# A change to a kernel

A Trainium2 kernel in raw Bass. Each change is traced through the code before it is run; then its result is given, and at the end why.

## The inputs

From the reference program:

~~~python
kernel_name = 'mk_seq_postln_d1_jaxref_r4_ac0502'
_drawn_inputs = setup_inputs
def setup_inputs(seed: int=0):
    np.random.seed(seed)
    _w = jnp.asarray
    def _L0_attn_setup():
        import jax, jax.numpy as jnp
        import numpy as np
        B, L, D, H = (4, 1024, 256, 16)
        LN_EPS = 1e-05
        def _gated_delta_rule(q, k, v, lam, beta, d):
            def step(S, inp):
                k_t, v_t, q_t = inp
                S = lam * S
                u = beta * (v_t - jnp.einsum('kv,k->v', S, k_t))
                S = S + k_t[:, None] * u[None, :]
                o = jnp.einsum('kv,k->v', S, q_t)
                return (S, o)
            def scan_one(k_h, v_h, q_h):
                S0 = jnp.zeros((d, d), dtype=q.dtype)
                _, o = jax.lax.scan(step, S0, (k_h, v_h, q_h))
                return o
            return jax.vmap(scan_one)(k, v, q)
        key = jax.random.key(seed)
        k0, k1 = jax.random.split(key, 2)
        x = jax.random.normal(k0, (B, L, D), dtype=jnp.float32)
        W = jax.random.normal(k1, (D, D), dtype=jnp.float32) / jnp.sqrt(D).astype(jnp.float32)
        ln_gamma = jnp.ones((D,), dtype=jnp.float32)
        ln_beta = jnp.zeros((D,), dtype=jnp.float32)
        eta = jnp.asarray(0.01, dtype=jnp.float32)
        lam_logit = jnp.asarray(np.log(0.99) - np.log(0.01), dtype=jnp.float32)
        return {'x': x, 'W': W, 'ln_gamma': ln_gamma, 'ln_beta': ln_beta, 'eta': eta, 'lam_logit': lam_logit}
    _L0_attn_in = _L0_attn_setup()
    def _L0_ffn_setup():
        import jax, jax.numpy as jnp
        import numpy as np
        DIM = 256
        HIDDEN = 768
        SCALE = 1.0 / 127.0
        def _dequant(w_int, dtype):
            return w_int.astype(dtype) * jnp.asarray(SCALE, dtype)
        key = jax.random.key(seed)
        k_x, k_g, k_u, k_d = jax.random.split(key, 4)
        x = jax.random.normal(k_x, (4, 512, DIM), dtype=jnp.float32)
        w_gate = jax.random.randint(k_g, (HIDDEN, DIM), -127, 128, dtype=jnp.int32)
        w_up = jax.random.randint(k_u, (HIDDEN, DIM), -127, 128, dtype=jnp.int32)
        w_down = jax.random.randint(k_d, (DIM, HIDDEN), -127, 128, dtype=jnp.int32)
        return {'x': x, 'w_gate': w_gate, 'w_up': w_up, 'w_down': w_down}
    _L0_ffn_in = _L0_ffn_setup()
    _d = {'L0_attn_x': _L0_attn_in['x'], 'L0_attn_W': _L0_attn_in['W'], 'L0_attn_ln_gamma': _L0_attn_in['ln_gamma'], 'L0_attn_ln_beta': _L0_attn_in['ln_beta'], 'L0_attn_eta': _L0_attn_in['eta'], 'L0_attn_lam_logit': _L0_attn_in['lam_logit'], 'L0_ffn_w_gate': _L0_ffn_in['w_gate'], 'L0_ffn_w_up': _L0_ffn_in['w_up'], 'L0_ffn_w_down': _L0_ffn_in['w_down']}
    _x0 = _d['L0_attn_x']
    _d['L0_attn_x'] = jax.random.normal(jax.random.fold_in(jax.random.key(seed), 1), (8, 2048, 256), dtype=_x0.dtype)
    del _x0
    return _d
def setup_inputs(seed=0):
    import zlib
    import numpy as np
    out = dict(_drawn_inputs(seed))
    spreads = {'L0_attn_ln_gamma': (1.0, 0.2), 'L0_attn_ln_beta': (0.0, 0.1)}
    factors = {}
    for name, (base, spread) in spreads.items():
        noise = np.random.default_rng([zlib.crc32(name.encode()), seed]).standard_normal(out[name].shape)
        drawn = base * np.exp(spread * noise) if base else spread * noise
        out[name] = jnp.asarray(drawn.astype(out[name].dtype))
    for name, factor in factors.items():
        out[name] = (out[name] * factor).astype(out[name].dtype)
    return out
~~~

## The kernel

This version passes the check below. Parts that the changes do not touch are left out, as marked.

~~~python
from contextlib import ExitStack
import concourse.bass as bass
from concourse import mybir
F32 = mybir.dt.float32
F16 = mybir.dt.float16
I32 = mybir.dt.int32
ALU = mybir.AluOpType
ACT = mybir.ActivationFunctionType
AX = mybir.AxisListType
P = 128
B, L, D = 8, 2048, 256
H, DH = 16, 16
C = P // B
NW = 4
T = NW * C
NS = L // T
TOK = NW * P
HID = 768
NHT = HID // P
LN_EPS = 1e-5
W_SCALE = 1.0 / 127.0
XS = 2048.0
WS = 1024.0
KS = 4096.0
TS = 256.0
RS = 64.0
SS = 1024.0
HS = 0.25
def build(nc, x, W, ln_gamma, ln_beta, eta, lam_logit, w_gate, w_up, w_down, out):
    ctx = ExitStack()
    with ctx:
        def sb(name, shape, dt=F32):
            return ctx.enter_context(nc.sbuf_tensor(name, shape, dt))
        def sem(name):
            return ctx.enter_context(nc.semaphore(name))
        ident = sb("ident", [P, P])
        ident16 = sb("ident16", [P, P], F16)
        w_t = sb("w_t", [P, 2, 2, D], F16)
        wg_t = sb("wg_t", [P, 2, HID], F16)
        wu_t = sb("wu_t", [P, 2, HID], F16)
        wd_t = sb("wd_t", [P, NHT, D], F16)
        gamma = sb("gamma", [P, D])
        lnb = sb("lnb", [P, D])
        sc = sb("sc", [P, 8])
        ETA, LOGIT, OML, LAM, BETA, NBETA, BETAS, BETAR = range(8)
        powers = sb("powers", [P, C + 1])
        rpowers = sb("rpowers", [P, C])
        step_of = sb("step_of", [P, C])
        ctmp = sb("ctmp", [P, 2, C])
        dcol = sb("dcol", [P, 1])
        kcol = sb("kcol", [P, 1])
        nmask = sb("nmask", [P, C, C])
        mhalf = sb("mhalf", [P, NW])
        minus = sb("minus", [P, NW])
        eps = sb("eps", [P, NW])
        epsq = sb("epsq", [P, NW])
        carrier = sb("carrier", [P, 1])
        xa = sb("xa", [P, NW, D])
        k16 = sb("k16", [P, 2, H, DH, 2, 2], F16)
        nb = sb("nb", [P, 2, NW, H])
        xt = sb("xt", [P, 2, 2, B, C, NW], F16)
        E = [sb(f"e{p}", [P, 2, H, B, C, NW], F16) for p in range(2)]
        gs = sb("gs", [P, H, C, NW])
        gh = sb("gh", [P, C, C, NW])
        xb = gh[:, :, :, :].rearrange("p i j n -> p (i j n)").bitcast(F16)\
            .rearrange("p (z h i n) -> p z h i n", z=2, h=H, i=C)
        tt = sb("tt", [P, C, C, NW])
        tmp = gs[:, 0:C - 1, :, :]
        t16 = gs[:, :, :, :].rearrange("p h j n -> p (h j n)").bitcast(F16)\
            .rearrange("p (z j i n) -> p z j i n", z=2, j=C, i=C)
        tb = sb("tb", [P, 2, H, B, C, NW], F16)
        kb = [sb(f"kb{g}", [P, H, B, DH, 2, 2], F16) for g in range(2)]
        v = sb("v", [P, 2, NW, D])
        S = sb("S", [P, D])
        S16 = sb("S16", [P, 2, D], F16)
        R = sb("R", [P, D])
        R16 = sb("R16", [P, 2, D], F16)
        U16 = sb("U16", [P, 2, 2, D], F16)
        bu = sb("bu", [P, D])
        xr = sb("xr", [P, NW, D])
        st1 = sb("st1", [P, NW, 6])
        mv1 = sb("mv1", [P, NW, 2])
        rs1 = sb("rs1", [P, NW])
        nm1 = sb("nm1", [P, NW])
        st2 = sb("st2", [P, NW, 6])
        mv2 = sb("mv2", [P, NW, 2])
        rs2 = sb("rs2", [P, NW])
        nm2 = sb("nm2", [P, NW])
        st3 = sb("st3", [P, NW, 6])
        mv3 = sb("mv3", [P, NW, 2])
        rs3 = sb("rs3", [P, NW])
        nm3 = sb("nm3", [P, NW])
        x1hi = sb("x1hi", [P, 2, TOK], F16)
        x1lo = sb("x1lo", [P, 2, TOK], F16)
        gate = sb("gate", [P, 2, TOK])
        res = gate[:, :, :].rearrange("p k (n d) -> p (k n) d", d=D)
        hhi = sb("hhi", [P, NHT, TOK], F16)
        hlo = sb("hlo", [P, NHT, TOK], F16)
        sq = hhi[:, 0:4, :].rearrange("p t m -> p (t m)").bitcast(F32)\
            .rearrange("p (n d) -> p n d", n=NW)
        pc = ctx.enter_context(nc.psum_tensor("pc", [P, 512], F32))
        pc2 = pc[:, :].rearrange("p (z d) -> p z d", z=2)
        pf = [ctx.enter_context(nc.psum_tensor(f"pf{i}", [P, 512], F32)) for i in range(2)]
        pg = [ctx.enter_context(nc.psum_tensor(f"pg{i}", [P, 512], F32)) for i in range(2)]
        pu = [ctx.enter_context(nc.psum_tensor(f"pu{i}", [P, 512], F32)) for i in range(2)]
        pd = ctx.enter_context(nc.psum_tensor("pd", [P, 512], F32))
        scr_x = nc.dram_tensor("scr_x", [2, P, 2, B, T], F16).ap()
        scr_g = nc.dram_tensor("scr_g", [B, C, H, T], F32).ap()
        scr_t = nc.dram_tensor("scr_t", [B, H, 2, C, T], F16).ap()
        PER = dict(
# ... lines 111 to 116 left out
            kb0=128, kb1=128,
            kp=4, r1=4, r0=4, rh=4, r=4,
            tp=4, u0=4, uh=4, u=4,
            sl=4, sp=4, s1=4, s0=4, sh=4, s=4,
            y0=4, y1=4, y=4,
            xr=64, xrb=1,
            bs1=4, ba1=4, mm1=1, ve1=1, rs1=1, nm1=1, yn=4, yg=1, res=1,
# ... lines 124 to 126 left out
        SEM = {name: sem("s_" + name) for name in PER}
# ... lines 128 to 133 left out
        s_wt = sem("s_wt")
        def n_of(eng, name, q, k=None):
            k = PER[name] if k is None else k
            if k <= 0:
                q, k = q - 1, k + PER[name]
            if isinstance(q, int):
                return q * PER[name] + k if q >= 0 else 0
            return eng.snap(q * PER[name] + k)
        def first_tokens(eng, q):
            return [q * T + n * C if isinstance(q, int) else eng.snap(q * T + n * C) for n in range(NW)]
        PARTS = [(0, 0), (0, 1), (1, 0), (1, 1)]
        PARTS3 = [(half, a, b) for half in range(2) for a, b in PARTS]
        def pe_products(pe, stationary, moving):
            for h in range(H):
                cols = slice(h * DH, (h + 1) * DH)
                for a in range(2):
                    last = pe.matmul(pc2[:, :, cols], stationary(h, a), moving[:, :, cols], start=a == 0, stop=a == 1)
            return last
        def pe_keys_by_state(pe, q, p, w):
            pe.wait_ge(SEM["s"], n_of(pe, "s", q, w))
            pe_products(pe, lambda h, z: E[p][:, z, h, :, :, w].rearrange("p b i -> p (b i)"),
                        S16).then_inc(SEM["kp"], 1)
        def pe_inverse_by_rest(pe, q, w):
            pe.wait_ge(SEM["r"], n_of(pe, "r", q, w + 1))
            if w == 0:
                pe.wait_ge(SEM["tb"], n_of(pe, "tb", q))
            pe_products(pe, lambda h, z: tb[:, z, h, :, :, w].rearrange("p b i -> p (b i)"),
                        R16).then_inc(SEM["tp"], 1)
        def pe_keys_by_update(pe, q, w):
            g = w // 2
            pe.wait_ge(SEM["u"], n_of(pe, "u", q, w + 1))
            if w % 2 == 0:
                pe.wait_ge(SEM[f"kb{g}"], n_of(pe, f"kb{g}", q))
            pe_products(pe, lambda h, z: kb[g][:, h, :, :, z, w % 2].rearrange("p b k -> p (b k)"),
                        U16[:, w % 2]).then_inc(SEM["sp"], 1)
        def pe_gram(pe, q, p, g):
            if g == 0:
# ... lines 171 to 181 left out
        def pe_static_out(pe, q, g):
            pe.wait_ge(SEM["g"], n_of(pe, "g", q, g + 1))
            for n in (2 * g, 2 * g + 1):
                for half, xz, wz in PARTS3:
                    last = pe.matmul(pf[g][:, (n % 2) * D:(n % 2 + 1) * D],
                                     xt[:, half, xz, :, :, n].rearrange("p b i -> p (b i)"),
                                     w_t[:, half, wz, :], start=(half, xz, wz) == PARTS3[0],
                                     stop=(half, xz, wz) == PARTS3[-1])
            last.then_inc(SEM["vp"], 1)
        def pe_transpose_keys(pe, q):
            pe.wait_ge(SEM["xa"], n_of(pe, "xa", q))
            pe.wait_ge(SEM["v"], n_of(pe, "v", q - 1))
            for half in range(2):
                for n in range(NW):
                    last = pe.transpose(pf[half][:, n * P:(n + 1) * P], xa[:, n, half * P:(half + 1) * P], ident[:, :])
                last.then_inc(SEM["xtp"], 1)
        def pe_transpose_x1(pe, q):
            pe.wait_ge(SEM["x1"], n_of(pe, "x1", q))
            pe.wait_ge(SEM["si"], n_of(pe, "si", q - 1))
            for half in range(2):
                for n in range(NW):
                    last = pe.transpose(pg[half][:, n * P:(n + 1) * P], xr[:, n, half * P:(half + 1) * P], ident[:, :])
                last.then_inc(SEM["x1p"], 1)
        def pe_hidden(pe, q, t):
            k = t % 2
            if t == 0:
                pe.wait_ge(SEM["x1l"], n_of(pe, "x1l", q))
                pe.wait_ge(SEM["r2"], n_of(pe, "r2", q - 1))
            if t >= 2:
                pe.wait_ge(SEM["h"], n_of(pe, "h", q, t - 1))
            for bank, wt in ((pg[k], wg_t), (pu[k], wu_t)):
                for half in range(2):
                    for part, xp in enumerate((x1hi, x1lo)):
                        last = pe.matmul(bank[:, :], wt[:, half, t * P:(t + 1) * P], xp[:, half, :],
                                         start=half + part == 0, stop=half + part == 2)
            last.then_inc(SEM["gu"], 1)
        def pe_down(pe, q, g, tiles):
            bank = (pd, pu[0])[g]
            pe.wait_ge(SEM["hl"], n_of(pe, "hl", q, tiles[-1] + 1))
            if tiles[0] == 0 and g == 1:
                pe.wait_ge(SEM["h"], n_of(pe, "h", q, NHT - 1))
            for n in (2 * g, 2 * g + 1):
                for t in tiles:
                    for part, hp in enumerate((hhi, hlo)):
                        last = pe.matmul(bank[:, (n % 2) * D:(n % 2 + 1) * D], hp[:, t, n * P:(n + 1) * P],
                                         wd_t[:, t, :], start=n % 2 + t + part == 0, stop=n % 2 + t + part == NHT + 1)
            if tiles[-1] == NHT - 1:
                last.then_inc(SEM["dn"], 1)
        def pe_step(pe, s, p, chain=True, front=True, early=True, post=True, tail=True):
            f, a, o_, t_ = s + 1, s + 2, s - 1, s - 2
            if chain:
# ... lines 233 to 243 left out
            if chain:
                pe_keys_by_update(pe, s, 0)
            if front:
                pe_gram(pe, f, 1 - p, 1)
            if chain:
                pe_keys_by_state(pe, s, p, 1)
            if front:
                pe_static_out(pe, f, 0)
            if chain:
                pe_inverse_by_rest(pe, s, 1)
            if front:
                pe_static_out(pe, f, 1)
            if chain:
# ... lines 257 to 267 left out
            if chain:
                pe_keys_by_update(pe, s, 2)
            if post:
                pe_hidden(pe, o_, 2)
            if early:
                pe_transpose_keys(pe, a)
            if chain:
                pe_keys_by_state(pe, s, p, 3)
            if post:
                pe_hidden(pe, o_, 3)
            if chain:
                pe_inverse_by_rest(pe, s, 3)
            if post:
                pe_hidden(pe, o_, 4)
            if chain:
                pe_keys_by_update(pe, s, 3)
            if post:
                pe_hidden(pe, o_, 5)
        def dve_split(dve, q, w, src, scale, dst, hi, lo):
            dve.tensor_scalar(dst[:, 0, :], src, scale, None, ALU.mult).then_inc(SEM[hi], 1)
            dve.wait_ge(SEM[hi], n_of(dve, hi, q, w + 1))
            dve.scalar_tensor_tensor(dst[:, 1, :], src, scale, dst[:, 0, :], ALU.mult, ALU.subtract)\
               .then_inc(SEM[lo], 1)
        def dve_rest(dve, q, p, w):
            dve.wait_ge(SEM["kp"], n_of(dve, "kp", q, w + 1))
            if w % 2 == 0:
                dve.wait_ge(SEM["v"], n_of(dve, "v", q, w // 2 + 1))
            dve.scalar_tensor_tensor(R[:, :], pc[:, 0:D], dcol[:, 0:1], v[:, p, w, :],
                                     ALU.mult, ALU.add).then_inc(SEM["r1"], 1)
            dve.wait_ge(SEM["r1"], n_of(dve, "r1", q, w + 1))
            dve.scalar_tensor_tensor(R[:, :], pc[:, D:2 * D], dcol[:, 0:1], R[:, :],
                                     ALU.mult, ALU.add).then_inc(SEM["r0"], 1)
            dve.wait_ge(SEM["r0"], n_of(dve, "r0", q, w + 1))
            dve_split(dve, q, w, R[:, :], RS, R16, "rh", "r")
        def dve_update(dve, q, w):
            dve.wait_ge(SEM["tp"], n_of(dve, "tp", q, w + 1))
            dve.wait_ge(SEM["y0"], n_of(dve, "y0", q, w - 1))
            dve.tensor_reduce(R[:, :], pc[:, :].rearrange("p (z d) -> p d z", z=2), AX.X, ALU.add)\
               .then_inc(SEM["u0"], 1)
            dve.wait_ge(SEM["u0"], n_of(dve, "u0", q, w + 1))
            dve_split(dve, q, w, R[:, :], 1.0 / TS, U16[:, w % 2], "uh", "u")
        def dve_state(dve, q, w):
            dve.wait_ge(SEM["s0"], n_of(dve, "s0", q, w))
            dve.tensor_scalar(S[:, :], S[:, :], powers[:, C:C + 1], None, ALU.mult).then_inc(SEM["sl"], 1)
            dve.wait_ge(SEM["sp"], n_of(dve, "sp", q, w + 1))
            dve.wait_ge(SEM["sl"], n_of(dve, "sl", q, w + 1))
            dve.scalar_tensor_tensor(S[:, :], pc[:, 0:D], sc[:, BETAS:BETAS + 1], S[:, :],
                                     ALU.mult, ALU.add).then_inc(SEM["s1"], 1)
            dve.wait_ge(SEM["s1"], n_of(dve, "s1", q, w + 1))
            dve.scalar_tensor_tensor(S[:, :], pc[:, D:2 * D], sc[:, BETAS:BETAS + 1], S[:, :],
                                     ALU.mult, ALU.add).then_inc(SEM["s0"], 1)
            dve.wait_ge(SEM["s0"], n_of(dve, "s0", q, w + 1))
            dve_split(dve, q, w, S[:, :], SS, S16, "sh", "s")
        def dve_transpose_keys(dve, q):
            for half in range(2):
                src = pf[half][:, :].rearrange("p (n t) -> p t n", n=NW)
                dst = xt[:, half].rearrange("p z b i n -> p z (b i) n")
                dve.wait_ge(SEM["xth"], n_of(dve, "xth", q, half + 1))
                dve.scalar_tensor_tensor(dst[:, 1], src, KS, dst[:, 0], ALU.mult, ALU.subtract)\
                   .then_inc(SEM["xt"], 1)
        def dve_scale_keys(dve, q):
            for g in range(2):
                src = xa[:, 2 * g:2 * g + 2, :].rearrange("p m c -> p c m")
                dst = k16[:, g].rearrange("p h k z m -> p z (h k) m")
                dve.wait_ge(SEM["k16h"], n_of(dve, "k16h", q, g + 1))
                dve.scalar_tensor_tensor(dst[:, 1], src, kcol[:, 0:1], dst[:, 0], ALU.mult, ALU.subtract)\
                   .then_inc(SEM["k16"], 1)
        def dve_key_norms(dve, q, p):
            dve.wait_ge(SEM["y1"], n_of(dve, "y1", q - 2))
            dve.wait_ge(SEM["sq"], n_of(dve, "sq", q))
            dve.tensor_reduce(nb[:, p, :, :], sq.rearrange("p n (h k) -> p n h k", h=H),
                              AX.X, ALU.add).then_inc(SEM["nr"], 1)
            dve.wait_ge(SEM["nr"], n_of(dve, "nr", q))
            dve.tensor_scalar(nb[:, p, :, :], nb[:, p, :, :], sc[:, BETAR:BETAR + 1], -0.5 / RS,
                              ALU.mult, ALU.add).then_inc(SEM["nb"], 1)
        def dve_mask_gram(dve, q):
            dve.wait_ge(SEM["gh"], n_of(dve, "gh", q))
            dve.tensor_tensor(gh[:, :, :, :], gh[:, :, :, :],
                              nmask[:, :, :, None].to_broadcast([P, C, C, NW]), ALU.mult)\
               .then_inc(SEM["tf"], 1)
        def dve_invert(dve, q, cols):
            for j in cols:
# ... lines 350 to 354 left out
                dve.tensor_tensor(tmp[:, m, 0:C - 1 - j, :],
                                  tt[:, m, j:j + 1, :].to_broadcast([P, j, C - 1 - j, NW]),
                                  gh[:, i, j, :][:, None].to_broadcast([P, j, C - 1 - j, NW]), ALU.mult)\
                   .then_inc(SEM["tf"], 1)
                dve.wait_ge(SEM["tf"], n_of(dve, "tf", q, 2 * j))
                dve.tensor_tensor(tt[:, m, i, :], tt[:, m, i, :], tmp[:, m, 0:C - 1 - j, :], ALU.add)\
                   .then_inc(SEM["tf"], 1)
        def dve_store_inverse(dve, q):
            src = tt[:, :, :, :].rearrange("p j i n -> p (j i n)")
            dst = t16[:, :, :, :, :].rearrange("p z j i n -> p z (j i n)")
            dve.wait_ge(SEM["t16h"], n_of(dve, "t16h", q))
            dve.scalar_tensor_tensor(dst[:, 1], src, TS, dst[:, 0], ALU.mult, ALU.subtract)\
               .then_inc(SEM["t16"], 1)
        def dve_load_residual(dve, q):
            dve.wait_ge(SEM["xr"], n_of(dve, "xr", q))
            dve.tensor_tensor(res, res, lnb[:, None, :].to_broadcast([P, NW, D]), ALU.add)\
               .then_inc(SEM["xrb"], 1)
        def dve_statistics(dve, q, z, src, ready, per, st, mv):
            for n in range(NW):
                if n % per == 0:
                    dve.wait_ge(SEM[ready], n_of(dve, ready, q, n // per + 1))
                dve.bn_stats(st[:, n, :], src[:, n, :]).then_inc(SEM[f"bs{z}"], 1)
            dve.wait_ge(SEM[f"nm{z}"], n_of(dve, f"nm{z}", q - 1))
            dve.wait_ge(SEM[f"bs{z}"], n_of(dve, f"bs{z}", q))
            dve.memset(carrier[:, :], 0.0)
            for n in range(NW):
                dve.bn_aggr(mv[:, n, :], st[:, n, :]).then_inc(SEM[f"ba{z}"], 1)
        def dve_attention_norm(dve, q, p):
            dve.wait_ge(SEM["yg"], n_of(dve, "yg", q))
            dve.wait_ge(SEM["xrb"], n_of(dve, "xrb", q))
            dve.tensor_tensor(res, res, v[:, p], ALU.add).then_inc(SEM["res"], 1)
        def dve_transpose_x1(dve, q):
            for half in range(2):
                dve.wait_ge(SEM["x1h"], n_of(dve, "x1h", q, half + 1))
                dve.scalar_tensor_tensor(x1lo[:, half, :], pg[half][:, :], XS, x1hi[:, half, :],
                                         ALU.mult, ALU.subtract).then_inc(SEM["x1l"], 1)
        def dve_multiply(dve, q, t):
            k = t % 2
            dve.wait_ge(SEM["si"], n_of(dve, "si", q, t + 1))
            dve.scalar_tensor_tensor(gate[:, k, :], pu[k][:, :], W_SCALE * HS / XS, gate[:, k, :],
                                     ALU.mult, ALU.mult).then_inc(SEM["h"], 1)
        def dve_add_ffn(dve, q, g):
            bank = (pd, pu[0])[g]
            dve.wait_ge(SEM["dn"], n_of(dve, "dn", q, g + 1))
            dve.scalar_tensor_tensor(xr[:, 2 * g:2 * g + 2, :], bank[:, :].rearrange("p (n d) -> p n d", n=2),
                                     W_SCALE / HS, xr[:, 2 * g:2 * g + 2, :], ALU.mult, ALU.add)\
               .then_inc(SEM["r2"], 1)
        def dve_step(dve, s, p, chain=True, front=True, early=True, post=True, tail=True):
            f, a, o_, t_ = s + 1, s + 2, s - 1, s - 2
            fp, op = 1 - p, 1 - p
# ... lines 405 to 431 left out
            if post:
                dve_transpose_x1(dve, o_)
            if front:
                dve_mask_gram(dve, f)
            if chain:
                dve_rest(dve, s, p, 2)
            if front:
                dve_invert(dve, f, range(1, 5))
                dve_key_norms(dve, f, fp)
            if chain:
                dve_update(dve, s, 2)
            if post:
                dve_multiply(dve, o_, 0)
            if front:
                dve_invert(dve, f, range(5, 8))
            if chain:
                dve_state(dve, s, 2)
            if post:
                dve_multiply(dve, o_, 1)
            if front:
                dve_invert(dve, f, range(8, 11))
            if early:
                dve_transpose_keys(dve, a)
            if chain:
                dve_rest(dve, s, p, 3)
            if post:
                dve_multiply(dve, o_, 2)
            if front:
                dve_invert(dve, f, range(11, C - 1))
            if chain:
                dve_update(dve, s, 3)
            if front:
                dve_store_inverse(dve, f)
            if post:
                dve_multiply(dve, o_, 3)
            if chain:
                dve_state(dve, s, 3)
            if post:
                dve_multiply(dve, o_, 4)
        def act_activate(act, q):
            act.wait_ge(SEM["xin"], n_of(act, "xin", q))
            act.activation(xa[:, :, :], xa[:, :, :], ACT.Tanh).then_inc(SEM["xa"], 1)
        def act_transpose_keys(act, q):
            for half in range(2):
                src = pf[half][:, :].rearrange("p (n t) -> p t n", n=NW)
                dst = xt[:, half].rearrange("p z b i n -> p z (b i) n")
                act.wait_ge(SEM["xtp"], n_of(act, "xtp", q, half + 1))
                if half == 0:
                    act.wait_ge(SEM["vp"], n_of(act, "vp", q - 1))
                    act.wait_ge(SEM["xtd"], n_of(act, "xtd", q - 1))
                act.activation(dst[:, 0], src, ACT.Copy, scale=KS).then_inc(SEM["xth"], 1)
        def act_scale_keys(act, q):
            act.wait_ge(SEM["kb0"], n_of(act, "kb0", q - 1))
            act.wait_ge(SEM["kb1"], n_of(act, "kb1", q - 1))
            for g in range(2):
                src = xa[:, 2 * g:2 * g + 2, :].rearrange("p m c -> p c m")
                dst = k16[:, g].rearrange("p h k z m -> p z (h k) m")
                act.activation(dst[:, 0], src, ACT.Copy, scale=kcol[:, 0:1]).then_inc(SEM["k16h"], 1)
        def act_static_out(act, q, p, g):
            act.wait_ge(SEM["vp"], n_of(act, "vp", q, g + 1))
            if g == 0:
                act.wait_ge(SEM["res"], n_of(act, "res", q - 2))
                act.wait_ge(SEM["out"], n_of(act, "out", q - 3))
            act.activation(v[:, p, 2 * g:2 * g + 2, :], pf[g][:, :].rearrange("p (n d) -> p n d", n=2),
                           ACT.Copy, scale=1.0 / (KS * WS)).then_inc(SEM["v"], 1)
        def act_gram(act, q, g):
            act.wait_ge(SEM["gp"], n_of(act, "gp", q, g + 1))
            if g == 0:
                act.wait_ge(SEM["td"], n_of(act, "td", q - 1))
            act.activation(gs[:, :, :, 2 * g:2 * g + 2].rearrange("p h j n -> p (h j) n"),
                           pf[g][:, :].rearrange("p (n c) -> p c n", n=2),
                           ACT.Copy, scale=1.0 / (KS * KS)).then_inc(SEM["g"], 1)
        def act_mask_gram(act, q):
            act.wait_ge(SEM["tf"], n_of(act, "tf", q, 1))
            act.wait_ge(SEM["t16"], n_of(act, "t16", q - 1))
            act.activation(tt[:, :, :, :], gh[:, :, :, :].rearrange("p i j n -> p j i n"), ACT.Copy)\
               .then_inc(SEM["tc"], 1)
        def act_store_inverse(act, q):
            src = tt[:, :, :, :].rearrange("p j i n -> p (j i n)")
            dst = t16[:, :, :, :, :].rearrange("p z j i n -> p z (j i n)")
            act.wait_ge(SEM["tf"], n_of(act, "tf", q))
            act.wait_ge(SEM["t1"], n_of(act, "t1", q))
            act.activation(dst[:, 0], src, ACT.Copy, scale=TS).then_inc(SEM["t16h"], 1)
        def act_normalise(act, q, z, dst, src, nm, rs, name):
            act.wait_ge(SEM[f"nm{z}"], n_of(act, f"nm{z}", q))
            for n in range(NW):
                act.activation(dst[:, n, :], src[:, n, :], ACT.Identity, bias=nm[:, n:n + 1],
                               scale=rs[:, n:n + 1]).then_inc(SEM[name], 1)
        def act_first_norm(act, q):
            act.wait_ge(SEM["o"], n_of(act, "o", q - 1))
            act_normalise(act, q, 2, xr, res, nm2, rs2, "x1")
        def act_last_norm(act, q, p):
            if isinstance(q, int) and q == NS - 1:
                act.wait_ge(SEM["out"], n_of(act, "out", q - 2))
            else:
                act.wait_ge(SEM["res"], n_of(act, "res", q + 1))
            act_normalise(act, q, 3, v[:, 1 - p], xr, nm3, rs3, "o")
        def act_transpose_x1(act, q):
            for half in range(2):
                act.wait_ge(SEM["x1p"], n_of(act, "x1p", q, half + 1))
                if half == 0:
                    act.wait_ge(SEM["gu"], n_of(act, "gu", q - 1))
                act.activation(x1hi[:, half, :], pg[half][:, :], ACT.Copy, scale=XS).then_inc(SEM["x1h"], 1)
        def act_hidden(act, q, t):
            k = t % 2
            act.wait_ge(SEM["gu"], n_of(act, "gu", q, t + 1))
            act.wait_ge(SEM["hl"], n_of(act, "hl", q, t - 1))
            act.activation(gate[:, k, :], pg[k][:, :], ACT.Silu, scale=W_SCALE / XS).then_inc(SEM["si"], 1)
        def act_multiply(act, q, t):
            act.wait_ge(SEM["h"], n_of(act, "h", q, t + 1))
            if t == 0:
                act.wait_ge(SEM["dn"], n_of(act, "dn", q - 1))
                if not (isinstance(q, int) and q + 2 >= NS):
                    act.wait_ge(SEM["nr"], n_of(act, "nr", q + 2))
            act.activation(hhi[:, t, :], gate[:, t % 2, :], ACT.Copy).then_inc(SEM["hh"], 1)
        def act_step(act, s, p, chain=True, front=True, early=True, post=True, tail=True):
            f, a, o_, t_ = s + 1, s + 2, s - 1, s - 2
            fp, op = 1 - p, 1 - p
            if tail:
                act_multiply(act, t_, NHT - 1)
            if post:
                act_normalise(act, o_, 1, v[:, op], v[:, op], nm1, rs1, "yn")
            if front:
                act_gram(act, f, 0)
                act_gram(act, f, 1)
            if tail:
                act_last_norm(act, t_, p)
            if front:
                act_scale_keys(act, f)
            if post:
                act_first_norm(act, o_)
                act_transpose_x1(act, o_)
            if front:
                act_mask_gram(act, f)
                act_static_out(act, f, fp, 0)
                act_static_out(act, f, fp, 1)
            if post:
                act_hidden(act, o_, 0)
                act_multiply(act, o_, 0)
                act_hidden(act, o_, 1)
            if early:
                act_activate(act, a)
            if post:
                act_multiply(act, o_, 1)
                act_hidden(act, o_, 2)
            if early:
                act_transpose_keys(act, a)
            if post:
                act_multiply(act, o_, 2)
                act_hidden(act, o_, 3)
            if front:
                act_store_inverse(act, f)
            if post:
                act_multiply(act, o_, 3)
                act_hidden(act, o_, 4)
                act_multiply(act, o_, 4)
                act_hidden(act, o_, 5)
        def pool_square(pool, q):
            pool.wait_ge(SEM["xa"], n_of(pool, "xa", q))
            pool.wait_ge(SEM["dn"], n_of(pool, "dn", q - 3))
            pool.wait_ge(SEM["nr"], n_of(pool, "nr", q - 1))
            pool.tensor_tensor(sq, xa[:, :, :], xa[:, :, :], ALU.mult).then_inc(SEM["sq"], 1)
        def pool_unit_diagonal(pool, q):
            pool.wait_ge(SEM["tc"], n_of(pool, "tc", q))
            one = powers[:, 0:1, None].to_broadcast([P, C, NW])
            pool.tensor_tensor(tt[:, :, :, :].rearrange("p j i n -> p (j i) n")[:, 0:C * C:C + 1, :],
                               one, one, ALU.mult).then_inc(SEM["t1"], 1)
        def pool_attention_out(pool, q, p, w):
            pool.wait_ge(SEM["u"], n_of(pool, "u", q, w + 1))
            if w == 0:
                pool.wait_ge(SEM["nb"], n_of(pool, "nb", q))
            pool.wait_ge(SEM["y"], n_of(pool, "y", q, w))
            pool.tensor_tensor(bu[:, :], U16[:, w % 2, 0, :], U16[:, w % 2, 1, :], ALU.add)\
                .then_inc(SEM["y0"], 1)
            pool.wait_ge(SEM["y0"], n_of(pool, "y0", q, w + 1))
            pool.tensor_tensor(bu[:, :].rearrange("p (h d) -> p h d", h=H),
                               bu[:, :].rearrange("p (h d) -> p h d", h=H),
                               nb[:, p, w, :, None].to_broadcast([P, H, DH]), ALU.mult)\
                .then_inc(SEM["y1"], 1)
            pool.wait_ge(SEM["y1"], n_of(pool, "y1", q, w + 1))
            pool.tensor_tensor(v[:, p, w, :], v[:, p, w, :], bu[:, :], ALU.add).then_inc(SEM["y"], 1)
        def pool_statistics(pool, q, z, mv, rs, prev, nm, epsilon):
            pool.wait_ge(SEM[f"ba{z}"], n_of(pool, f"ba{z}", q))
            pool.wait_ge(SEM[prev], n_of(pool, prev, q - 1))
            pool.tensor_tensor(nm[:, :], mv[:, :, 0], minus[:, :], ALU.mult).then_inc(SEM[f"mm{z}"], 1)
            pool.tensor_tensor(rs[:, :], mv[:, :, 1], epsilon[:, :], ALU.add).then_inc(SEM[f"ve{z}"], 1)
            pool.wait_ge(SEM[f"ve{z}"], n_of(pool, f"ve{z}", q))
            pool.tensor_tensor(rs[:, :], rs[:, :], mhalf[:, :], ALU.pow).then_inc(SEM[f"rs{z}"], 1)
            pool.wait_ge(SEM[f"mm{z}"], n_of(pool, f"mm{z}", q))
            pool.wait_ge(SEM[f"rs{z}"], n_of(pool, f"rs{z}", q))
            pool.tensor_tensor(nm[:, :], nm[:, :], rs[:, :], ALU.mult).then_inc(SEM[f"nm{z}"], 1)
        def pool_attention_norm(pool, q, p):
            pool.wait_ge(SEM["yn"], n_of(pool, "yn", q))
            pool.tensor_tensor(v[:, p], v[:, p], gamma[:, None, :].to_broadcast([P, NW, D]), ALU.mult)\
                .then_inc(SEM["yg"], 1)
        def pool_multiply(pool, q, t):
            pool.wait_ge(SEM["hh"], n_of(pool, "hh", q, t + 1))
            pool.tensor_tensor(hlo[:, t, :], gate[:, t % 2, :], hhi[:, t, :], ALU.subtract).then_inc(SEM["hl"], 1)
        def pool_step(pool, s, p, chain=True, front=True, early=True, post=True, tail=True):
            f, a, o_, t_ = s + 1, s + 2, s - 1, s - 2
            op = 1 - p
# ... lines 633 to 659 left out
        def sp_load_x(sp, q):
            at = first_tokens(sp, q)
            sp.wait_ge(SEM["xtp"], n_of(sp, "xtp", q - 1))
            sp.sem_inc(s_hop, 1)
            sp.wait_ge(SEM["sq"], n_of(sp, "sq", q - 1))
            sp.sem_inc(s_hop, 1)
            sp.wait_ge(SEM["k16"], n_of(sp, "k16", q - 1))
            for n in range(NW):
                sp.dma_start(xa[:, n, :], x[:, bass.ds(at[n], C), :]).then_inc(SEM["xin"], 16)
        def sp_store_keys(sp, q):
            for half in range(2):
                sp.wait_ge(SEM["xt"], n_of(sp, "xt", q, half + 1))
                sp.sem_inc(s_hop, 1)
                sp.wait_ge(SEM["e"], n_of(sp, "e", q - 1))
                sp.dma_start(scr_x[half], xt[:, half].rearrange("p z b i n -> p z b (i n)"))\
                  .then_inc(SEM["xtd"], 16)
        def sp_spread_keys(sp, q, p):
            src = scr_x.rearrange("f (h k) z b t -> k z (f h) b t", k=DH)
            sp.wait_ge(SEM["xtd"], n_of(sp, "xtd", q))
            sp.sem_inc(s_hop, 1)
            sp.wait_ge(SEM["kp"], n_of(sp, "kp", q - 2))
            for b in range(B):
                for z in range(2):
                    sp.dma_start(E[p][DH * b:DH * (b + 1), z, :, b].rearrange("k h i n -> k h (i n)"),
                                 src[:, z, :, b, :]).then_inc(SEM["e"], 16)
        def sp_spread_packed_keys(sp, q):
            src = scr_x.rearrange("f (h k) z b t -> k z (f h) b t", k=DH)
            sp.wait_ge(SEM["tf"], n_of(sp, "tf", q - 1))
            sp.sem_inc(s_hop, 1)
            sp.wait_ge(SEM["xtd"], n_of(sp, "xtd", q))
            for b in range(B):
                for z in range(2):
                    sp.dma_start(xb[DH * b:DH * (b + 1), z].rearrange("k h i n -> k h (i n)"),
                                 src[:, z, :, b, :]).then_inc(SEM["e"], 16)
        def sp_store_gram(sp, q):
            sp.wait_ge(SEM["g"], n_of(sp, "g", q))
            sp.sem_inc(s_hop, 1)
            sp.wait_ge(SEM["gh"], n_of(sp, "gh", q - 1))
            sp.dma_start(scr_g.rearrange("b i h t -> (b i) (h t)"),
                         gs[:, :, :, :].rearrange("p h j n -> p (h j n)")).then_inc(SEM["gd"], 16)
        def sp_load_gram(sp, q):
            sp.wait_ge(SEM["gd"], n_of(sp, "gd", q))
            sp.sem_inc(s_hop, 1)
            sp.wait_ge(SEM["tf"], n_of(sp, "tf", q - 1))
            for b in range(B):
                sp.dma_start(gh[H * b:H * (b + 1), :, :, :].rearrange("h i j n -> h i (j n)"),
                             scr_g[b].rearrange("i h t -> h i t")).then_inc(SEM["gh"], 16)
        def sp_store_inverse(sp, q):
            sp.wait_ge(SEM["t16"], n_of(sp, "t16", q))
            sp.sem_inc(s_hop, 1)
            sp.wait_ge(SEM["tb"], n_of(sp, "tb", q - 1))
            sp.dma_start(scr_t.rearrange("b h z j t -> (b h) (z j t)"),
                         t16[:, :, :, :, :].rearrange("p z j i n -> p (z j i n)")).then_inc(SEM["td"], 16)
        def sp_load_inverse(sp, q):
            sp.wait_ge(SEM["td"], n_of(sp, "td", q))
            sp.sem_inc(s_hop, 1)
            sp.wait_ge(SEM["tp"], n_of(sp, "tp", q - 1))
            for b in range(B):
                for z in range(2):
                    sp.dma_start(tb[C * b:C * (b + 1), z, :, b].rearrange("j h i n -> j h (i n)"),
                                 scr_t[b, :, z].rearrange("h j t -> j h t")).then_inc(SEM["tb"], 16)
        def sp_load_kb(sp, q, g):
            sp.wait_ge(SEM["k16"], n_of(sp, "k16", q, g + 1))
            sp.sem_inc(s_hop, 1)
            sp.wait_ge(SEM["sp"], n_of(sp, "sp", q - 1, 2 * g + 2))
            for b in range(B):
                rows = slice(C * b, C * (b + 1))
                sp.dma_start(kb[g][rows, :, b].rearrange("i h k z m -> i h (k z m)"),
                             k16[rows, g].rearrange("i h k z m -> i h (k z m)")).then_inc(SEM[f"kb{g}"], 16)
        def sp_load_residual(sp, q):
            at = first_tokens(sp, q)
            sp.wait_ge(SEM["hl"], n_of(sp, "hl", q - 1))
            for n in range(NW):
                sp.dma_start(res[:, n, :], x[:, bass.ds(at[n], C), :]).then_inc(SEM["xr"], 16)
        def sp_store_out(sp, q, p):
            at = first_tokens(sp, q)
            for n in range(NW):
                sp.wait_ge(SEM["o"], n_of(sp, "o", q, n + 1))
                if n == 0:
                    sp.sem_inc(s_hop, 1)
                    sp.wait_ge(SEM["out"], n_of(sp, "out", q - 1))
                sp.dma_start(out[:, bass.ds(at[n], C), :], v[:, 1 - p, n, :]).then_inc(SEM["out"], 16)
        def sp_step(sp, s, p, chain=True, front=True, early=True, post=True, tail=True):
            f, a, o_, t_ = s + 1, s + 2, s - 1, s - 2
            if post:
                sp_load_residual(sp, o_)
            if chain:
                sp_load_kb(sp, s, 1)
            if front:
                sp_store_gram(sp, f)
                sp_load_gram(sp, f)
            if tail:
                sp_store_out(sp, t_, p)
            if early:
                sp_load_x(sp, a)
            if front:
                sp_load_kb(sp, f, 0)
            if early:
                sp_store_keys(sp, a)
                sp_spread_keys(sp, a, p)
            if front:
                sp_store_inverse(sp, f)
            if early:
                sp_spread_packed_keys(sp, a)
            if front:
                sp_load_inverse(sp, f)
        def all_steps(eng, step):
            step(eng, -2, 0, chain=False, front=False, post=False, tail=False)
            step(eng, -1, 1, chain=False, post=False, tail=False)
            step(eng, 0, 0, post=False, tail=False)
            step(eng, 1, 1, tail=False)
            with eng.Fori(1, NS // 2 - 1) as i:
                step(eng, i * 2, 0)
                step(eng, i * 2 + 1, 1)
            step(eng, NS - 2, 0, early=False)
            step(eng, NS - 1, 1, front=False, early=False)
            step(eng, NS, 0, chain=False, front=False, early=False)
            step(eng, NS + 1, 1, chain=False, front=False, early=False, post=False)
        as_u32 = lambda a: a.bitcast(mybir.dt.uint32)
        block = ctx.enter_context(nc.Block())
        w_nat = v[:, 0, 0:2, :]
        wg_nat = E[1][:, 0, 0:8].rearrange("p h b i n -> p (h b i n)").bitcast(I32)[:, 0:NHT * D]\
            .rearrange("p (t d) -> p t d", t=NHT)
        wu_nat = E[1][:, 0, 8:16].rearrange("p h b i n -> p (h b i n)").bitcast(I32)[:, 0:NHT * D]\
            .rearrange("p (t d) -> p t d", t=NHT)
        wd_nat = E[1][:, 1, 0:8].rearrange("p h b i n -> p (h b i n)").bitcast(I32)[:, 0:2 * HID]\
            .rearrange("p (t d) -> p t d", t=2)
        wg16 = tb[:, 0, 0:4].rearrange("p h b i n -> p (h b i n)")[:, 0:NHT * D]\
            .rearrange("p (t d) -> p t d", t=NHT)
        wu16 = tb[:, 0, 4:8].rearrange("p h b i n -> p (h b i n)")[:, 0:NHT * D]\
            .rearrange("p (t d) -> p t d", t=NHT)
        wd16 = tb[:, 0, 8:12].rearrange("p h b i n -> p (h b i n)")[:, 0:2 * HID]\
            .rearrange("p (t d) -> p t d", t=2)
        ps16 = [pg[0][:, 0:256].bitcast(F16), pg[1][:, 0:256].bitcast(F16)]
        jobs = []
        for dst, src in ((wg_t, wg16), (wu_t, wu16)):
            for half in range(2):
                for t0 in range(0, NHT, 2):
                    jobs.append(([src[:, t0 + a, half * P:(half + 1) * P] for a in range(2)],
                                 dst[:, half, t0 * P:(t0 + 2) * P]))
        for t in range(NHT):
            jobs.append(([wd16[:, a, t * P:(t + 1) * P] for a in range(2)], wd_t[:, t, :]))
        NJ = len(jobs)
        N_SETUP = 4 + 1 + 8 + 2 * C + 7 + 1 + (C - 1)
        @block.sync
        def _(eng):
            bc = lambda a, n: a.rearrange("(o n) -> o n", o=1).to_broadcast([P, n])
            eng.dma_start(sc[:, ETA:ETA + 1], eta.to_broadcast([P, 1])).then_inc(s_ld, 16)
            eng.dma_start(sc[:, LOGIT:LOGIT + 1], lam_logit.to_broadcast([P, 1])).then_inc(s_ld, 16)
            eng.dma_start(w_nat, W.rearrange("(a p) d -> p a d", p=P)).then_inc(s_ld, 16)
            eng.dma_start(wg_nat, w_gate.rearrange("(t p) d -> p t d", p=P)).then_inc(s_ld, 16)
# ... lines 811 to 839 left out
        def _(eng):
            eng.wait_ge(s_ld, 16 * 8)
            eng.activation(sc[:, OML:OML + 1], sc[:, LOGIT:LOGIT + 1], ACT.Sigmoid, scale=-1.0).then_inc(s_a0, 1)
            all_steps(eng, act_step)
        @block.vector
        def _(eng):
            n = [0]
            def link(ins):
                n[0] += 1
                ins.then_inc(s_c, 1)
                eng.wait_ge(s_c, n[0])
# ... lines 851 to 856 left out
            for j, (_, dst) in enumerate(jobs):
                eng.wait_ge(s_ps, j + 1)
                eng.tensor_copy(dst, ps16[j % 2][:, 0:2 * P]).then_inc(s_wt, 1)
            eng.wait_ge(s_ps, NJ + 1)
            w_ps = pu[0][:, :].rearrange("p (a d) -> p a d", a=2)
# ... lines 862 to 910 left out
_INS = ['L0_attn_x', 'L0_attn_W', 'L0_attn_ln_gamma', 'L0_attn_ln_beta', 'L0_attn_eta', 'L0_attn_lam_logit',
        'L0_ffn_w_gate', 'L0_ffn_w_up', 'L0_ffn_w_down']
def kernel(**inputs):
# ... lines 914 to 918 left out
    for name in _INS:
# ... lines 920 to 923 left out
        args.append(nc.dram_tensor(name, a.shape, mybir.dt.from_np(a.dtype), kind="ExternalInput").ap())
    args.append(nc.dram_tensor("y_out", (B, L, D), F32, kind="ExternalOutput").ap())
# ... lines 926 to 929 left out
~~~

## The check

Each version is built for the chip and then run in the instruction-level simulator with its race detector on. The run must end, and the outputs must be finite and agree with the reference within bounds. A version can fail by a data race, a semaphore race, a deadlock, NaN or inf, wrong values, a read of memory that it has not written, or a refusal by the build. The simulator fills memory that was never written with NaN and refuses most reads of bytes that still belong to an earlier tile.

## Change 1, to the kernel above

~~~diff
--- before.py
+++ after.py
@@ -34,7 +34,6 @@
         def sem(name):
             return ctx.enter_context(nc.semaphore(name))
         ident = sb("ident", [P, P])
-        ident16 = sb("ident16", [P, P], F16)
         w_t = sb("w_t", [P, 2, 2, D], F16)
         wg_t = sb("wg_t", [P, 2, HID], F16)
         wu_t = sb("wu_t", [P, 2, HID], F16)
@@ -44,9 +43,6 @@
         sc = sb("sc", [P, 8])
         ETA, LOGIT, OML, LAM, BETA, NBETA, BETAS, BETAR = range(8)
         powers = sb("powers", [P, C + 1])
-        rpowers = sb("rpowers", [P, C])
-        step_of = sb("step_of", [P, C])
-        ctmp = sb("ctmp", [P, 2, C])
         dcol = sb("dcol", [P, 1])
         kcol = sb("kcol", [P, 1])
         nmask = sb("nmask", [P, C, C])
@@ -74,19 +70,20 @@
         S = sb("S", [P, D])
         S16 = sb("S16", [P, 2, D], F16)
         R = sb("R", [P, D])
+        Sp = sb("Sp", [P, D])
+        Rs = Sp
         R16 = sb("R16", [P, 2, D], F16)
         U16 = sb("U16", [P, 2, 2, D], F16)
         bu = sb("bu", [P, D])
         xr = sb("xr", [P, NW, D])
         st1 = sb("st1", [P, NW, 6])
+        st2 = st3 = st1
         mv1 = sb("mv1", [P, NW, 2])
         rs1 = sb("rs1", [P, NW])
         nm1 = sb("nm1", [P, NW])
-        st2 = sb("st2", [P, NW, 6])
         mv2 = sb("mv2", [P, NW, 2])
         rs2 = sb("rs2", [P, NW])
         nm2 = sb("nm2", [P, NW])
-        st3 = sb("st3", [P, NW, 6])
         mv3 = sb("mv3", [P, NW, 2])
         rs3 = sb("rs3", [P, NW])
         nm3 = sb("nm3", [P, NW])
@@ -283,11 +280,6 @@
                 pe_keys_by_update(pe, s, 3)
             if post:
                 pe_hidden(pe, o_, 5)
-        def dve_split(dve, q, w, src, scale, dst, hi, lo):
-            dve.tensor_scalar(dst[:, 0, :], src, scale, None, ALU.mult).then_inc(SEM[hi], 1)
-            dve.wait_ge(SEM[hi], n_of(dve, hi, q, w + 1))
-            dve.scalar_tensor_tensor(dst[:, 1, :], src, scale, dst[:, 0, :], ALU.mult, ALU.subtract)\
-               .then_inc(SEM[lo], 1)
         def dve_rest(dve, q, p, w):
             dve.wait_ge(SEM["kp"], n_of(dve, "kp", q, w + 1))
             if w % 2 == 0:
@@ -295,29 +287,31 @@
             dve.scalar_tensor_tensor(R[:, :], pc[:, 0:D], dcol[:, 0:1], v[:, p, w, :],
                                      ALU.mult, ALU.add).then_inc(SEM["r1"], 1)
             dve.wait_ge(SEM["r1"], n_of(dve, "r1", q, w + 1))
-            dve.scalar_tensor_tensor(R[:, :], pc[:, D:2 * D], dcol[:, 0:1], R[:, :],
+            dve.scalar_tensor_tensor(Rs[:, :], pc[:, D:2 * D], dcol[:, 0:1], R[:, :],
                                      ALU.mult, ALU.add).then_inc(SEM["r0"], 1)
             dve.wait_ge(SEM["r0"], n_of(dve, "r0", q, w + 1))
-            dve_split(dve, q, w, R[:, :], RS, R16, "rh", "r")
+            dve.wait_ge(SEM["rh"], n_of(dve, "rh", q, w + 1))
+            dve.scalar_tensor_tensor(R16[:, 1, :], Rs[:, :], RS, R16[:, 0, :], ALU.mult, ALU.subtract)\
+               .then_inc(SEM["r"], 1)
         def dve_update(dve, q, w):
-            dve.wait_ge(SEM["tp"], n_of(dve, "tp", q, w + 1))
-            dve.wait_ge(SEM["y0"], n_of(dve, "y0", q, w - 1))
-            dve.tensor_reduce(R[:, :], pc[:, :].rearrange("p (z d) -> p d z", z=2), AX.X, ALU.add)\
+            dve.wait_ge(SEM["uh"], n_of(dve, "uh", q, w + 1))
+            dve.scalar_tensor_tensor(R[:, :], pc[:, 0:D], 1.0 / TS, U16[:, w % 2, 0, :], ALU.mult, ALU.subtract)\
                .then_inc(SEM["u0"], 1)
             dve.wait_ge(SEM["u0"], n_of(dve, "u0", q, w + 1))
-            dve_split(dve, q, w, R[:, :], 1.0 / TS, U16[:, w % 2], "uh", "u")
+            dve.scalar_tensor_tensor(U16[:, w % 2, 1, :], pc[:, D:2 * D], 1.0 / TS, R[:, :], ALU.mult, ALU.add)\
+               .then_inc(SEM["u"], 1)
         def dve_state(dve, q, w):
-            dve.wait_ge(SEM["s0"], n_of(dve, "s0", q, w))
-            dve.tensor_scalar(S[:, :], S[:, :], powers[:, C:C + 1], None, ALU.mult).then_inc(SEM["sl"], 1)
             dve.wait_ge(SEM["sp"], n_of(dve, "sp", q, w + 1))
             dve.wait_ge(SEM["sl"], n_of(dve, "sl", q, w + 1))
-            dve.scalar_tensor_tensor(S[:, :], pc[:, 0:D], sc[:, BETAS:BETAS + 1], S[:, :],
+            dve.scalar_tensor_tensor(Sp[:, :], pc[:, 0:D], sc[:, BETAS:BETAS + 1], S[:, :],
                                      ALU.mult, ALU.add).then_inc(SEM["s1"], 1)
             dve.wait_ge(SEM["s1"], n_of(dve, "s1", q, w + 1))
-            dve.scalar_tensor_tensor(S[:, :], pc[:, D:2 * D], sc[:, BETAS:BETAS + 1], S[:, :],
+            dve.scalar_tensor_tensor(S[:, :], pc[:, D:2 * D], sc[:, BETAS:BETAS + 1], Sp[:, :],
                                      ALU.mult, ALU.add).then_inc(SEM["s0"], 1)
             dve.wait_ge(SEM["s0"], n_of(dve, "s0", q, w + 1))
-            dve_split(dve, q, w, S[:, :], SS, S16, "sh", "s")
+            dve.wait_ge(SEM["sh"], n_of(dve, "sh", q, w + 1))
+            dve.scalar_tensor_tensor(S16[:, 1, :], S[:, :], SS, S16[:, 0, :], ALU.mult, ALU.subtract)\
+               .then_inc(SEM["s"], 1)
         def dve_transpose_keys(dve, q):
             for half in range(2):
                 src = pf[half][:, :].rearrange("p (n t) -> p t n", n=NW)
@@ -468,6 +462,19 @@
                 dve_state(dve, s, 3)
             if post:
                 dve_multiply(dve, o_, 4)
+        def act_rest(act, q, w):
+            act.wait_ge(SEM["r1"], n_of(act, "r1", q, w + 1))
+            act.activation(R16[:, 0, :], R[:, :], ACT.Copy, scale=RS).then_inc(SEM["rh"], 1)
+        def act_update(act, q, w):
+            act.wait_ge(SEM["tp"], n_of(act, "tp", q, w + 1))
+            act.wait_ge(SEM["y0"], n_of(act, "y0", q, w - 1))
+            act.activation(U16[:, w % 2, 0, :], pc[:, 0:D], ACT.Copy, scale=1.0 / TS).then_inc(SEM["uh"], 1)
+        def act_state(act, q, w):
+            act.wait_ge(SEM["s1"], n_of(act, "s1", q, w + 1))
+            act.activation(S16[:, 0, :], Sp[:, :], ACT.Copy, scale=SS).then_inc(SEM["sh"], 1)
+        def act_decay(act, q, w):
+            act.wait_ge(SEM["s"], n_of(act, "s", q, w))
+            act.activation(S[:, :], S[:, :], ACT.Copy, scale=powers[:, C:C + 1]).then_inc(SEM["sl"], 1)
         def act_activate(act, q):
             act.wait_ge(SEM["xin"], n_of(act, "xin", q))
             act.activation(xa[:, :, :], xa[:, :, :], ACT.Tanh).then_inc(SEM["xa"], 1)
@@ -549,40 +556,73 @@
             fp, op = 1 - p, 1 - p
             if tail:
                 act_multiply(act, t_, NHT - 1)
+            if chain:
+                act_decay(act, s, 0)
+                act_rest(act, s, 0)
             if post:
                 act_normalise(act, o_, 1, v[:, op], v[:, op], nm1, rs1, "yn")
             if front:
                 act_gram(act, f, 0)
+            if chain:
+                act_update(act, s, 0)
+                act_state(act, s, 0)
+            if front:
                 act_gram(act, f, 1)
+            if chain:
+                act_decay(act, s, 1)
+                act_rest(act, s, 1)
             if tail:
                 act_last_norm(act, t_, p)
             if front:
                 act_scale_keys(act, f)
-            if post:
-                act_first_norm(act, o_)
-                act_transpose_x1(act, o_)
-            if front:
-                act_mask_gram(act, f)
+            if chain:
+                act_update(act, s, 1)
+            if front:
                 act_static_out(act, f, fp, 0)
                 act_static_out(act, f, fp, 1)
             if post:
+                act_first_norm(act, o_)
+            if chain:
+                act_state(act, s, 1)
+            if post:
+                act_transpose_x1(act, o_)
+            if chain:
+                act_decay(act, s, 2)
+            if front:
+                act_mask_gram(act, f)
+            if chain:
+                act_rest(act, s, 2)
+            if post:
                 act_hidden(act, o_, 0)
+            if chain:
+                act_update(act, s, 2)
+            if post:
                 act_multiply(act, o_, 0)
                 act_hidden(act, o_, 1)
             if early:
                 act_activate(act, a)
+            if chain:
+                act_state(act, s, 2)
+                act_decay(act, s, 3)
             if post:
                 act_multiply(act, o_, 1)
                 act_hidden(act, o_, 2)
             if early:
                 act_transpose_keys(act, a)
+            if chain:
+                act_rest(act, s, 3)
             if post:
                 act_multiply(act, o_, 2)
                 act_hidden(act, o_, 3)
+            if chain:
+                act_update(act, s, 3)
             if front:
                 act_store_inverse(act, f)
             if post:
                 act_multiply(act, o_, 3)
+            if chain:
+                act_state(act, s, 3)
+            if post:
                 act_hidden(act, o_, 4)
                 act_multiply(act, o_, 4)
                 act_hidden(act, o_, 5)
@@ -775,6 +815,10 @@
             step(eng, NS - 1, 1, front=False, early=False)
             step(eng, NS, 0, chain=False, front=False, early=False)
             step(eng, NS + 1, 1, chain=False, front=False, early=False, post=False)
+        ident16 = gate[:, 0, 0:P // 2].bitcast(F16)
+        rpowers = gate[:, 1, 0:C]
+        step_of = gate[:, 1, C:2 * C]
+        ctmp = gate[:, 1, 2 * C:4 * C].rearrange("p (a c) -> p a c", a=2)
         as_u32 = lambda a: a.bitcast(mybir.dt.uint32)
         block = ctx.enter_context(nc.Block())
         w_nat = v[:, 0, 0:2, :]
~~~

### Trace

1. Hunks in order. (a) `ident16`, `rpowers`, `step_of`, `ctmp` lose their own SBUF and become views of `gate`. (b) New `Sp` [P, D] F32, with `Rs = Sp`; `st2 = st3 = st1`. (c) `dve_split` goes. `dve_rest`, `dve_update` and `dve_state` keep the low halves. (d) New ACT functions `act_rest` (rh), `act_update` (uh), `act_state` (sh) and `act_decay` (sl) write `R16`, `U16`, `S16` high halves and `S`. (e) `act_step` is reordered with those calls, and `act_static_out` moves ahead of `act_first_norm`. (f) The views of `gate` are defined before the setup blocks.

2. Does the SBUF still fit? Per partition: ident 512, w_t 2048, wg/wu/wd 9216, gamma and lnb 2048, sc 32, powers 68, dcol/kcol/carrier 12, nmask 1024, the four [P, NW] constants 64, xa 4096, k16 4096, nb 512, xt 4096, E 65536, gs/gh/tt 12288, tb 32768, kb 32768, v 8192, S/S16/R/Sp/R16/U16/bu 8192, xr 4096, st1 96, mv/rs/nm 192, x1hi/x1lo 4096, gate 4096, hhi/hlo 12288. The sum is 212432. The Trainium skill's SBUF page gives 224 KiB less 16 KiB, 212992. Padding small tensors to 32 bytes adds 272: 212704. Padding to 64 would already push the earlier version to 213056, so it cannot be the rule if that version builds under this limit. The growth, 1024 − 704 = 320, fits with 288 to spare.

3. `dve_rest` values: r1 gives R = pc0·dcol + v, and `act_rest` writes `R16[:, 0]` = f16(R·RS). Then `Rs` = pc1·dcol + R and low = Rs·RS − high. High plus low is the full rest; pc1 is the small low-half product, so F16 loses nothing that matters. DVE waits r0 and rh before low. Each instruction has at most one PSUM input.

4. `dve_update`: high = f16(pc0/TS), R = pc0/TS − high, low = pc1/TS + R; the sum equals the old reduced value. The removed waits were tp and y0(w−1); both now stand in `act_update`, and DVE reaches them through uh. At w=0, `n_of(y0, q, -1)` becomes q−1, k=3, covering w=2 of the previous step, the last user of slot 0. At q=0 it is 0. Could ACT and DVE read bank `pc` together? `dve.wait_ge(SEM["uh"], ...)` precedes DVE's read, and PE's next write waits u. No bank conflict.

5. `dve_state`: `act_decay` waits s(q, w), which DVE raises after its last read of `S`, scales S in place and raises sl. s1 waits sl(w+1) and sp. `S` = pc1·BETAS + Sp, high from Sp, low = S·SS − high. At q=0, w=0 the wait is for 0. Who wrote `S` and `powers`? Setup, in lines left out; ACT has by then run `act_mask_gram(0)`, waiting tf that DVE raises after its own setup. Which engine clears `S` is not printed.

6. Does `Rs = Sp` collide? Sp is read by ACT in `act_state`, and DVE waits sh before raising s, ahead of the next `dve_rest`. The other way, Rs is last read by the low half that raises r; tp, u and sp follow r before s1. R is read by ACT under rh, which DVE waits before u0 writes R. Closed both ways.

7. Old readers of the high halves: `R16[:, 0]` is rewritten after r1(w+1), which lies behind kp(w+1), s(w), sp(w) and tp(w). `S16[:, 0]` is rewritten after s1, behind sp(w+1), later in PE program order than kp(w+1). U16's PE reader two chunks back is before the current tp. No reader is still open.

8. Shared `st1`: `bn_stats` and `bn_aggr` all run on VectorE, whose queue is strict FIFO. Writes after earlier writes are behind the bs wait. What remains is a write after an older `bn_aggr` read in queue order; z=2's `res` lies behind yg, yn, nm1 and ba1. The order around z=3 stands in left-out `dve_step` lines.

9. Views of `gate`: ident16 takes floats 0–63 of row 0, the others floats 0–63 of row 1; disjoint. The first later write is `sp_load_residual(0)` at s=1, whose hl wait is 0. Does it race setup? SP issues it after `sp_load_inverse(1)`, having waited td(1) and hence t16(1) from DVE, which comes after DVE's setup and its s_ps waits on PE's transposes. No printed step reads the four names. Ordered.

10. Deadlock, second half of a middle step, s=4. ACT: state(1), transpose_x1, decay(2), mask_gram(5), rest(2), hidden(3,0), update(2), multiply 0. DVE: transpose_x1(3), mask_gram(5), rest(2), invert 1–4, key_norms(5), update(2), multiply 0. `act_multiply(3,0)` waits nr(5), given before DVE's update(2). ACT's mask_gram needs tf 1, given before DVE rest(2). Next ACT hidden 1, activate, state(2), decay(3), multiply 1, hidden 2, transpose_keys, rest(3); DVE state(2), multiply 1, transpose_keys, rest(3). PE runs update(2), hidden 2, transpose_keys, state(3) in agreement. Then ACT multiply 2, hidden 3, update(3), store_inverse, multiply 3, state(3); DVE multiply 2, invert, update(3), store_inverse, multiply 3, state(3). PE hidden 4 needs h 3, raised by then. No cycle.

11. First half: ACT runs multiply(2,5), decay 0, rest 0, normalise 1, gram 0, update 0, state 0, gram 1, decay 1, rest 1, last_norm, scale_keys, update 1, static_out, first_norm, state 1. DVE must therefore give multiply(2,5) before rest 0's rh wait, statistics 1 before update 0, res(3) before update 1, and statistics 2 before state 1. Those DVE lines are left out, as are Pool's; no cycle shows in what is printed. `act_static_out(5)` waits out(2), stored by SP after gram(5), which ACT has already given. kb0(4) and kb1(4), for `act_scale_keys(5)`, need only earlier work.

12. First and last trips: at s=0 there is no post or tail, so the ACT chain only meets gram, scale_keys and static_out. At s=NS−1 there is no front; `act_last_norm` waits res(NS−2), which is produced in that step. `Copy` with a [P, 1] scale already serves `act_scale_keys`, so operands are legal.

13. Weighing: values agree, semaphores keep one incrementing engine, and buffers are ordered. The riskiest new access is ACT's read of `pc` beside DVE's, closed by the `uh` wait. The remaining risk is the unseen first half of `dve_step` against ACT's new order, and the narrow SBUF margin. The forecast is a pass.

Verdict before the run: it passes the check (chance of passing: 80 in 100).

### Result

The version passed the check. It also gave the right result on a Trainium2 chip.

## Why change 1 passed

A near version was refused by the build:

~~~text
AssertionError: ran out of SBUF while allocating tensor hlo (dt.float16[128, 6, 512]); need 6144B, have 3520B (base=225824, top=229344)
  line 972, in kernel: build(nc, *args)
  line 101, in build: hlo = sb("hlo", [P, NHT, TOK], F16)
  line 33, in sb: return ctx.enter_context(nc.sbuf_tensor(name, shape, dt))
~~~

From that version to this one:

~~~diff
--- before.py
+++ after.py
@@ -35,5 +35,4 @@
             return ctx.enter_context(nc.semaphore(name))
         ident = sb("ident", [P, P])
-        ident16 = sb("ident16", [P, P], F16)
         w_t = sb("w_t", [P, 2, 2, D], F16)
         wg_t = sb("wg_t", [P, 2, HID], F16)
@@ -45,7 +44,4 @@
         ETA, LOGIT, OML, LAM, BETA, NBETA, BETAS, BETAR = range(8)
         powers = sb("powers", [P, C + 1])
-        rpowers = sb("rpowers", [P, C])
-        step_of = sb("step_of", [P, C])
-        ctmp = sb("ctmp", [P, 2, C])
         dcol = sb("dcol", [P, 1])
         kcol = sb("kcol", [P, 1])
@@ -75,7 +71,6 @@
         S16 = sb("S16", [P, 2, D], F16)
         R = sb("R", [P, D])
-        Rs = sb("Rs", [P, D])
-        Sd = sb("Sd", [P, D])
         Sp = sb("Sp", [P, D])
+        Rs = Sp
         R16 = sb("R16", [P, 2, D], F16)
         U16 = sb("U16", [P, 2, 2, D], F16)
@@ -83,12 +78,11 @@
         xr = sb("xr", [P, NW, D])
         st1 = sb("st1", [P, NW, 6])
+        st2 = st3 = st1
         mv1 = sb("mv1", [P, NW, 2])
         rs1 = sb("rs1", [P, NW])
         nm1 = sb("nm1", [P, NW])
-        st2 = sb("st2", [P, NW, 6])
         mv2 = sb("mv2", [P, NW, 2])
         rs2 = sb("rs2", [P, NW])
         nm2 = sb("nm2", [P, NW])
-        st3 = sb("st3", [P, NW, 6])
         mv3 = sb("mv3", [P, NW, 2])
         rs3 = sb("rs3", [P, NW])
@@ -310,5 +304,5 @@
             dve.wait_ge(SEM["sp"], n_of(dve, "sp", q, w + 1))
             dve.wait_ge(SEM["sl"], n_of(dve, "sl", q, w + 1))
-            dve.scalar_tensor_tensor(Sp[:, :], pc[:, 0:D], sc[:, BETAS:BETAS + 1], Sd[:, :],
+            dve.scalar_tensor_tensor(Sp[:, :], pc[:, 0:D], sc[:, BETAS:BETAS + 1], S[:, :],
                                      ALU.mult, ALU.add).then_inc(SEM["s1"], 1)
             dve.wait_ge(SEM["s1"], n_of(dve, "s1", q, w + 1))
@@ -480,6 +474,6 @@
             act.activation(S16[:, 0, :], Sp[:, :], ACT.Copy, scale=SS).then_inc(SEM["sh"], 1)
         def act_decay(act, q, w):
-            act.wait_ge(SEM["s0"], n_of(act, "s0", q, w))
-            act.activation(Sd[:, :], S[:, :], ACT.Copy, scale=powers[:, C:C + 1]).then_inc(SEM["sl"], 1)
+            act.wait_ge(SEM["s"], n_of(act, "s", q, w))
+            act.activation(S[:, :], S[:, :], ACT.Copy, scale=powers[:, C:C + 1]).then_inc(SEM["sl"], 1)
         def act_activate(act, q):
             act.wait_ge(SEM["xin"], n_of(act, "xin", q))
@@ -822,4 +816,8 @@
             step(eng, NS, 0, chain=False, front=False, early=False)
             step(eng, NS + 1, 1, chain=False, front=False, early=False, post=False)
+        ident16 = gate[:, 0, 0:P // 2].bitcast(F16)
+        rpowers = gate[:, 1, 0:C]
+        step_of = gate[:, 1, C:2 * C]
+        ctmp = gate[:, 1, 2 * C:4 * C].rearrange("p (a c) -> p a c", a=2)
         as_u32 = lambda a: a.bitcast(mybir.dt.uint32)
         block = ctx.enter_context(nc.Block())
~~~

SBUF space is the tightest point. The near version's message: `hlo` needs 6144 B, 3520 B are left (base 225824, top 229344), so it is 2624 B short. That version kept `ident16` (256), `rpowers` and `step_of` (64 each), `ctmp` (128), `Rs` and `Sd` (1024 each), and `st2` and `st3` (96 each): 2752 B. Without them the base of `hlo` is 223072, its end 229216, and 128 B remain. The deciding rule is the allocator's top, from the message.

Each shared buffer then needs an order, which the code supplies. `Rs = Sp`: DVE waits `sh` before raising `s`, so ACT has read `Sp` before the next `Rs` write; `s1` comes after `r`, `tp` and `sp`. Decaying `S` in place needs `act.wait_ge(SEM["s"], ...)`; the near version waited on `s0`, which suited a separate `Sd` but comes before DVE's low-half read of `S`. That in-place form with `s0` was not run. The setup views in `gate` end before `sp_load_residual(0)`, which SP issues after waiting `td(1)`. `st1` is used by VectorE alone, and before its next `bn_stats` VectorE waits on an increment of its own that comes after the old `bn_aggr`: `r2` ahead of z=3, `res` ahead of z=2, and the chain's waits, such as `r1` and `r0`, ahead of z=1. ACT's read of `pc` precedes DVE's through `uh`.

The trace in hindsight. Step 2, with step 6 for `Rs` and step 5 for the in-place `S`, decided it. Step 2 is false in "fits with 288 to spare": the top is 229344 and the end is 229216, so 128 B are spare; its byte sums 212432 and 212704 recount correctly. Step 12 is false in "only meets gram, scale_keys and static_out": at s=0 `front` and `early` are on, so `act_step` also runs `act_mask_gram`, `act_activate`, `act_transpose_keys` and `act_store_inverse` among the chain calls; the outcome does not turn on it. The other printed-line steps hold. Steps 5, 8, 9, 10 and 11 rested partly on left-out lines: which engine clears `S`, the `st1` order around z=3, the setup's users of the `gate` views, part of `pe_step`, and the first half of `dve_step` with Pool. The simulator pass and the stated correct chip result leave no deadlock or wrong value there.

To carry over. When an edit adds buffers close to the SBUF limit and pays by aliasing others, add up the bytes against the allocator's real top, then for each alias find the wait between the last old read and the first new write, including the later wait that an in-place update needs.
